# Slot counts for the neighbour-message tiles of layer 0 and the hidden and transposed tiles of layer 1

A Trainium2 kernel in Tile, reviewed for correctness before it was run.

## The reference

~~~python
import numpy as np
import jax
import jax.numpy as jnp
def _softmax(x, axis=-1):
    return jax.nn.softmax(x, axis=axis)
def _gelu(x):
    return jax.nn.gelu(x, approximate=True)
def _silu(x):
    return jax.nn.silu(x)
def _sigmoid(x):
    return jax.nn.sigmoid(x)
def _layernorm(x, axis=-1, eps=1e-5):
    m = jnp.mean(x, axis=axis, keepdims=True)
    v = jnp.var(x, axis=axis, keepdims=True)
    return (x - m) / jnp.sqrt(v + eps)
def _scatter_add(tgt, idx, src, axis=0):
    return tgt.at[idx].add(src)
def _segment_sum(src, seg, n):
    return jax.ops.segment_sum(src, seg, n)
kernel_name = 'mk_adj_preln_d2_adj_256_47933f'
def setup_inputs(seed: int = 0):
    np.random.seed(seed)
    _w = jnp.asarray
    def _rec_inputs():
        import jax
        import jax.numpy as jnp
        _gk = jax.random.key(seed)
        x = 7.22e-05 + 1 * jax.random.normal(jax.random.fold_in(_gk, 1), (128, 128, 256), jnp.float32)
        _a = jax.random.bernoulli(jax.random.fold_in(_gk, 2), 0.125, (128, 128, 128))
        _a = jnp.logical_or(_a, jnp.swapaxes(_a, -1, -2))
        _a = jnp.logical_or(_a, jnp.eye(128, dtype=bool))
        _af = _a.astype(jnp.float32)
        adj = _af
        return x, adj
    x, adj = _rec_inputs()
    def _L0_gnn_setup():
        import jax, jax.numpy as jnp
        import numpy as np
        from jax import lax
        DIM = 256
        EPS = 1e-05
        def _bn(h, g, b, m, v):
            scale = g / jnp.sqrt(v + EPS)
            return h * scale[None, :, None] + (b - m * scale)[None, :, None]
        def _conv1d(h, w, pad):
            return lax.conv_general_dilated(h, w, window_strides=(1,), padding=[(pad, pad)], dimension_numbers=('NCH', 'OIH', 'NCH'))
        key = jax.random.key(seed)
        ks = jax.random.split(key, 16)
        bs, n, d = (16, 2048, DIM)
        s = 0.05
        return {'x': jax.random.normal(ks[0], (bs, n, d), jnp.float32), 'mask': jnp.ones((bs, n, n), jnp.float32), 'w_se': jax.random.normal(ks[1], (3, d), jnp.float32) * s, 'b_se': jnp.zeros((3,), jnp.float32), 'conv1_w': jax.random.normal(ks[2], (d, d, 1), jnp.float32) * s, 'bn1_g': jnp.ones((d,), jnp.float32), 'bn1_b': jnp.zeros((d,), jnp.float32), 'bn1_m': jnp.zeros((d,), jnp.float32), 'bn1_v': jnp.ones((d,), jnp.float32), 'conv2_w': jax.random.normal(ks[3], (d, d, 17), jnp.float32) * s, 'bn2_g': jnp.ones((d,), jnp.float32), 'bn2_b': jnp.zeros((d,), jnp.float32), 'bn2_m': jnp.zeros((d,), jnp.float32), 'bn2_v': jnp.ones((d,), jnp.float32), 'w_msg': jax.random.normal(ks[4], (d, d), jnp.float32) * s, 'b_msg': jnp.zeros((d,), jnp.float32), 'w_ih': jax.random.normal(ks[5], (3 * d, 2 * d), jnp.float32) * s, 'b_ih': jnp.zeros((3 * d,), jnp.float32), 'w_hh': jax.random.normal(ks[6], (3 * d, d), jnp.float32) * s, 'b_hh': jnp.zeros((3 * d,), jnp.float32)}
    _L0_gnn_all = _L0_gnn_setup()
    _L0_gnn_in = {k: v for k, v in _L0_gnn_all.items() if k in ('w_se', 'b_se', 'conv1_w', 'bn1_g', 'bn1_b', 'bn1_m', 'bn1_v', 'conv2_w', 'bn2_g', 'bn2_b', 'bn2_m', 'bn2_v', 'w_msg', 'b_msg', 'w_ih', 'b_ih', 'w_hh', 'b_hh', )}
    del _L0_gnn_all
    def _L1_gnn_setup():
        import jax, jax.numpy as jnp
        import numpy as np
        GROUPS = [list(range(25)), [0, 1, 2, 3, 4, 5, 6, 7, 8], [0, 9, 10, 11, 12, 13, 14], [6, 7, 8, 12, 13, 14], [3, 4, 5, 9, 10, 11]]
        B, N, D_IN, D_HID = (8192, 25, 256, 512)
        def _graph_conv(x, adj, W, b):
            n = adj.shape[-1]
            A = adj + jnp.eye(n, dtype=adj.dtype)
            deg = jnp.sum(A, axis=-1)
            deg_safe = jnp.where(deg == 0, 1.0, deg)
            dinv = jnp.where(deg == 0, 0.0, deg_safe ** (-0.5))
            norm_adj = dinv[:, :, None] * A * dinv[:, None, :]
            support = jnp.einsum('bnd,de->bne', x, W)
            out = jnp.einsum('bnm,bme->bne', norm_adj, support) + b
            return jax.nn.relu(out)
        key = jax.random.key(seed)
        ks = jax.random.split(key, 7)
        s1 = float(np.sqrt(6.0 / (D_IN + D_HID)))
        s2 = float(np.sqrt(6.0 / (D_HID + D_IN)))
        return {'x': jax.random.normal(ks[0], (B, N, D_IN), dtype=jnp.float32), 'adj': jax.random.uniform(ks[1], (B, N, N), dtype=jnp.float32), 'W1': jax.random.uniform(ks[2], (5, D_IN, D_HID), jnp.float32, -s1, s1), 'b1': jnp.zeros((5, D_HID), dtype=jnp.float32), 'W2': jax.random.uniform(ks[3], (5, D_HID, D_IN), jnp.float32, -s2, s2), 'b2': jnp.zeros((5, D_IN), dtype=jnp.float32), 'fusion_w': jnp.ones((5,), dtype=jnp.float32)}
    _L1_gnn_all = _L1_gnn_setup()
    _L1_gnn_in = {k: v for k, v in _L1_gnn_all.items() if k in ('W1', 'b1', 'W2', 'b2', 'fusion_w', )}
    del _L1_gnn_all
    return {
        "x": x,
        "adj": adj,
        "L0_gnn_w_se": _L0_gnn_in["w_se"],
        "L0_gnn_b_se": _L0_gnn_in["b_se"],
        "L0_gnn_conv1_w": _L0_gnn_in["conv1_w"],
        "L0_gnn_bn1_g": _L0_gnn_in["bn1_g"],
        "L0_gnn_bn1_b": _L0_gnn_in["bn1_b"],
        "L0_gnn_bn1_m": _L0_gnn_in["bn1_m"],
        "L0_gnn_bn1_v": _L0_gnn_in["bn1_v"],
        "L0_gnn_conv2_w": _L0_gnn_in["conv2_w"],
        "L0_gnn_bn2_g": _L0_gnn_in["bn2_g"],
        "L0_gnn_bn2_b": _L0_gnn_in["bn2_b"],
        "L0_gnn_bn2_m": _L0_gnn_in["bn2_m"],
        "L0_gnn_bn2_v": _L0_gnn_in["bn2_v"],
        "L0_gnn_w_msg": _L0_gnn_in["w_msg"],
        "L0_gnn_b_msg": _L0_gnn_in["b_msg"],
        "L0_gnn_w_ih": _L0_gnn_in["w_ih"],
        "L0_gnn_b_ih": _L0_gnn_in["b_ih"],
        "L0_gnn_w_hh": _L0_gnn_in["w_hh"],
        "L0_gnn_b_hh": _L0_gnn_in["b_hh"],
        "L1_gnn_W1": _L1_gnn_in["W1"],
        "L1_gnn_b1": _L1_gnn_in["b1"],
        "L1_gnn_W2": _L1_gnn_in["W2"],
        "L1_gnn_b2": _L1_gnn_in["b2"],
        "L1_gnn_fusion_w": _L1_gnn_in["fusion_w"],
    }
def reference(x, adj, L0_gnn_w_se, L0_gnn_b_se, L0_gnn_conv1_w, L0_gnn_bn1_g, L0_gnn_bn1_b, L0_gnn_bn1_m, L0_gnn_bn1_v, L0_gnn_conv2_w, L0_gnn_bn2_g, L0_gnn_bn2_b, L0_gnn_bn2_m, L0_gnn_bn2_v, L0_gnn_w_msg, L0_gnn_b_msg, L0_gnn_w_ih, L0_gnn_b_ih, L0_gnn_w_hh, L0_gnn_b_hh, L1_gnn_W1, L1_gnn_b1, L1_gnn_W2, L1_gnn_b2, L1_gnn_fusion_w):
    import jax
    import jax.numpy as jnp
    def _L0_gnn_ref(x, mask, w_se, b_se, conv1_w, bn1_g, bn1_b, bn1_m, bn1_v, conv2_w, bn2_g, bn2_b, bn2_m, bn2_v, w_msg, b_msg, w_ih, b_ih, w_hh, b_hh):
        import jax, jax.numpy as jnp
        import numpy as np
        from jax import lax
        DIM = 256
        EPS = 1e-05
        def _bn(h, g, b, m, v):
            scale = g / jnp.sqrt(v + EPS)
            return h * scale[None, :, None] + (b - m * scale)[None, :, None]
        def _conv1d(h, w, pad):
            return lax.conv_general_dilated(h, w, window_strides=(1,), padding=[(pad, pad)], dimension_numbers=('NCH', 'OIH', 'NCH'))
        d = x.shape[-1]
        xc = jnp.transpose(x, (0, 2, 1))
        h = _bn(_conv1d(xc, conv1_w, 0), bn1_g, bn1_b, bn1_m, bn1_v)
        h = jax.nn.relu(h)
        h = _bn(_conv1d(h, conv2_w, 8), bn2_g, bn2_b, bn2_m, bn2_v)
        x_conv = jnp.transpose(jax.nn.relu(h + xc), (0, 2, 1))
        s = x @ w_se.T + b_se
        sq = jnp.sum(s * s, axis=-1)
        dist = sq[:, :, None] + sq[:, None, :] - 2.0 * jnp.einsum('bnd,bmd->bnm', s, s)
        A = jnp.exp(-dist) * mask
        msg = jax.nn.relu(x @ w_msg.T + b_msg)
        x_nmp = jnp.einsum('bnm,bmd->bnd', A, msg)
        x_in = jnp.concatenate([x_conv, x_nmp], axis=-1)
        gi = x_in @ w_ih.T + b_ih
        gh = x @ w_hh.T + b_hh
        gi_r, gi_z, gi_n = (gi[..., :d], gi[..., d:2 * d], gi[..., 2 * d:])
        gh_r, gh_z, gh_n = (gh[..., :d], gh[..., d:2 * d], gh[..., 2 * d:])
        r = jax.nn.sigmoid(gi_r + gh_r)
        z = jax.nn.sigmoid(gi_z + gh_z)
        nn_ = jnp.tanh(gi_n + r * gh_n)
        return (1.0 - z) * nn_ + z * x
    def _L1_gnn_ref(x, adj, W1, b1, W2, b2, fusion_w):
        import jax, jax.numpy as jnp
        import numpy as np
        GROUPS = [list(range(25)), [0, 1, 2, 3, 4, 5, 6, 7, 8], [0, 9, 10, 11, 12, 13, 14], [6, 7, 8, 12, 13, 14], [3, 4, 5, 9, 10, 11]]
        B, N, D_IN, D_HID = (8192, 25, 256, 512)
        def _graph_conv(x, adj, W, b):
            n = adj.shape[-1]
            A = adj + jnp.eye(n, dtype=adj.dtype)
            deg = jnp.sum(A, axis=-1)
            deg_safe = jnp.where(deg == 0, 1.0, deg)
            dinv = jnp.where(deg == 0, 0.0, deg_safe ** (-0.5))
            norm_adj = dinv[:, :, None] * A * dinv[:, None, :]
            support = jnp.einsum('bnd,de->bne', x, W)
            out = jnp.einsum('bnm,bme->bne', norm_adj, support) + b
            return jax.nn.relu(out)
        norm_w = jax.nn.softmax(fusion_w)
        fused = jnp.zeros_like(x)
        for g, idx_list in enumerate(GROUPS):
            idx = jnp.asarray(idx_list)
            x_g = x[:, idx, :]
            adj_g = adj[:, idx][:, :, idx]
            h = _graph_conv(x_g, adj_g, W1[g], b1[g])
            out_g = _graph_conv(h, adj_g, W2[g], b2[g])
            fused = fused.at[:, idx, :].add(norm_w[g] * out_g)
        return fused
    h = jnp.maximum(_layernorm(x, axis=-1), 0.0)
    x = x + _L0_gnn_ref(h, adj, L0_gnn_w_se, L0_gnn_b_se, L0_gnn_conv1_w, L0_gnn_bn1_g, L0_gnn_bn1_b, L0_gnn_bn1_m, L0_gnn_bn1_v, L0_gnn_conv2_w, L0_gnn_bn2_g, L0_gnn_bn2_b, L0_gnn_bn2_m, L0_gnn_bn2_v, L0_gnn_w_msg, L0_gnn_b_msg, L0_gnn_w_ih, L0_gnn_b_ih, L0_gnn_w_hh, L0_gnn_b_hh)
    h = jnp.maximum(_layernorm(x, axis=-1), 0.0)
    x = x + _L1_gnn_ref(h, adj, L1_gnn_W1, L1_gnn_b1, L1_gnn_W2, L1_gnn_b2, L1_gnn_fusion_w)
    return x
~~~

## The kernel before

This version deadlocked:

~~~text
DeadlockException: Deadlock detected!
Tile xms1_2525 (needed by I-2526, InstDMACopy from kernel.py::414) is waiting for a slot of tag 'xnmp' of pool 'fr' (bufs=1); all of that tag's slots are held by xms0_2472.
If the tiles on a line above must be live at the same time, raise bufs= for their tag or give some of them another tag.
  line 836, in kernel: with tile.TileContext(nc) as tc:
~~~

~~~python
from contextlib import ExitStack
import numpy as np
import concourse.bass as bass
import concourse.tile as tile
from concourse import mybir
from concourse._compat import with_exitstack
FP = mybir.dt.float32
AF = mybir.ActivationFunctionType
ALU = mybir.AluOpType
PSUM = bass.MemoryType.PSUM
DRAM = bass.MemoryType.DRAM
B, N, D = 128, 128, 256
TAPS, PAD = 17, 8
HID = 512
EPS = 1e-5
P = 128
GB = 4
NQ = B // GB
F = 48
OB = F - TAPS + 1
NB = N // OB
BG = P // NB
BQ = BG // GB
NBAT = B // BG
NF = F // 2 - 1
NSLOT = 72
NPART = 8
CQ, CR = D // 4, D // 16
HB = NB // 2 * F
SB = 16
QS = SB // GB
NBLK = B // SB
GROUPS = [list(range(25)), list(range(9)), [0, 9, 10, 11, 12, 13, 14],
          [6, 7, 8, 12, 13, 14], [3, 4, 5, 9, 10, 11]]
NG = len(GROUPS)
SIZES = [len(g) for g in GROUPS]
OFFS = [sum(SIZES[:i]) for i in range(NG)]
NR = sum(SIZES)
NN = 25
RP = 64
WIDE = 32
def _runs():
    out = []
    for g, nodes in enumerate(GROUPS):
        i = 0
        while i < len(nodes):
            j = i
            while j + 1 < len(nodes) and nodes[j + 1] == nodes[j] + 1:
                j += 1
            out.append((OFFS[g] + i, nodes[i], j - i + 1))
            i = j + 1
    return out
def _fourier():
    fwd = np.zeros((P, F, NB))
    inv = np.zeros((P, OB * NB // 2))
    tap = np.zeros((TAPS, NSLOT))
    i, t = np.arange(OB), np.arange(TAPS)
    for b in range(NB):
        for u in range(F):
            n = OB * b + u - PAD
            if 0 <= n < N:
                fwd[n, 0, b], fwd[n, 1, b] = 1, (-1) ** u
                for f in range(1, NF + 1):
                    th = 2 * np.pi * ((f * u) % F) / F
                    fwd[n, 2 * f, b], fwd[n, 2 * f + 1, b] = np.cos(th), -np.sin(th)
    for b in range(NB // 2):
        s = slice(b * OB, (b + 1) * OB)
        inv[b * F, s], inv[b * F + 1, s] = 1 / F, (-1.0) ** i / F
        for f in range(1, NF + 1):
            th = 2 * np.pi * ((f * i) % F) / F
            inv[b * F + 2 * f, s] = 2 / F * np.cos(th)
            inv[b * F + 2 * f + 1, s] = -2 / F * np.sin(th)
    tap[:, 0], tap[:, 1] = 1, (-1.0) ** t
    for f in range(1, NF + 1):
        th = 2 * np.pi * ((f * t) % F) / F
        vr, vi = np.cos(th), np.sin(th)
        tap[:, 3 * f - 1], tap[:, 3 * f], tap[:, 3 * f + 1] = vr, -(vr + vi), vi - vr
    tap4 = np.zeros((P, NSLOT))
    for r in range(4):
        tap4[32 * r:32 * r + TAPS] = tap
    return fwd.reshape(P, F * NB), inv, tap4
def _constants():
    row_node = [n for g in GROUPS for n in g]
    row_group = [i for i, g in enumerate(GROUPS) for _ in g]
    fwd, inv, tap = _fourier()
    parts = {
        "ident": np.eye(P),
        "ones2": np.kron(np.eye(2), np.ones((RP, RP))),
        "et": np.zeros((P, 2 * RP)),
        "same": np.zeros((P, RP)),
        "diag": np.zeros((P, RP)),
        "e4": np.zeros((P, P)),
        "s2": np.zeros((P, 2 * WIDE)),
        "grp": np.zeros((P, NG)),
        "sgrp": np.zeros((P, 2 * NG)),
        "grpt": np.zeros((P, P)),
        "mhalf": np.full((P, 8), -0.5),
        "fwd": fwd, "inv": inv, "tap": tap,
        "sel": np.zeros((P, P)),
        "emb": np.zeros((P, 12)),
    }
    roles = {0: [(2, 2, 0), (0, 0, 1), (1, 1, 0), (0, 0, 1)],
             1: [(0, 0, -1), (0, 0, 1), (1, 1, 0), (1, 1, 0)],
             2: [(1, 1, 0), (1, 1, 0), (0, 0, -1), (0, 0, 1)]}
    for j in range(GB):
        for role, factors in roles.items():
            for ch in range(3):
                k = WIDE * j + 3 * role + ch
                parts["sel"][ch, k] = 1
                parts["emb"][k] = np.array(factors).T.reshape(-1)
    for r, (n, g) in enumerate(zip(row_node, row_group)):
        for s in range(2):
            k = s * RP + r
            parts["et"][n, k] = 1
            parts["same"][k, [i for i in range(NR) if row_group[i] == g]] = 1
            parts["diag"][k, r] = 1
            for j in (s, s + 2):
                parts["e4"][k, j * WIDE + n] = 1
            parts["s2"][k, s * WIDE + n] = 1
            parts["grp"][k, g] = 1
            parts["sgrp"][k, s * NG + g] = 1
            parts["grpt"][g, k] = 1
    at, o = {}, 0
    for name, a in parts.items():
        at[name] = (o, o + a.shape[1])
        o += a.shape[1]
    return np.concatenate(list(parts.values()), 1).astype(np.float32), at
CONSTS, CAT = _constants()
VECS = [("bn1_g", 2), ("bn1_b", 2), ("bn1_m", 2), ("bn1_v", 2), ("bn2_g", 2), ("bn2_b", 2),
        ("bn2_m", 2), ("bn2_v", 2), ("b_ih", 6), ("b_hh", 6), ("b1", 20), ("b_se", 1)]
VAT, _o = {}, 0
for _n, _k in VECS:
    VAT[_n] = (_o, _o + _k)
    _o += _k
NVEC = _o
class Lane:
    def __init__(self, programs, ahead=1, weight=1.0):
        self.waiting, self.ahead, self.weight = list(programs), ahead, weight
        self.running = []
        self.done = 0.0
    def fill(self, now):
        while self.waiting and len(self.running) < self.ahead:
            self.running.append([self.waiting.pop(0), now])
        return bool(self.running)
    def first(self):
        return min(self.running, key=lambda r: r[1])
class Order:
    def __init__(self):
        self.now = 0.0
    def run(self, *lanes, until=None):
        for lane in lanes:
            lane.done = 0.0
        while True:
            live = [lane for lane in lanes if lane.fill(self.now)]
            if not live or (until is not None and until not in live):
                return
            live.sort(key=lambda lane: lane.done / lane.weight)
            picks = [(lane, lane.first()) for lane in live]
            lane, r = next((p for p in picks if p[1][1] <= self.now),
                           min(picks, key=lambda p: p[1][1]))
            self.now = max(self.now, r[1])
            step = next(r[0], None)
            if step is None:
                lane.running.remove(r)
                continue
            self.now += step[0]
            lane.done += step[0]
            r[1] = self.now + step[1]
@with_exitstack
def kernel_body(ctx: ExitStack, tc: tile.TileContext, x, adj, consts, vecs, w_se, conv1_w,
                    conv2_w, w_msg, b_msg, w_ih, w_hh, W1, W2, b2, fusion_w, out):
    nc = tc.nc
    ctx.enter_context(tc.manual_schedule())
    dr = ctx.enter_context(tc.tile_pool(name="dr", bufs=1, space=DRAM))
    cp = ctx.enter_context(tc.tile_pool(name="cp", bufs=1))
    wp = ctx.enter_context(tc.tile_pool(name="wp", bufs=1))
    io = ctx.enter_context(tc.tile_pool(name="io", bufs=2))
    fr = ctx.enter_context(tc.tile_pool(name="fr", bufs=1))
    f2 = ctx.enter_context(tc.tile_pool(name="f2", bufs=2))
    pacc = ctx.enter_context(tc.tile_pool(name="pacc", bufs=4, space=PSUM))
    ptmp = ctx.enter_context(tc.tile_pool(name="ptmp", bufs=4, space=PSUM))
    hTd = [dr.tile([P, 2, 512], FP, name=f"hTd{q}") for q in range(NQ)]
    wfd = dr.tile([P, NPART, NSLOT, CQ], FP, name="wfd")
    xmd = [dr.tile([P, 2, 512], FP, name=f"xmd{q}") for q in range(BQ)]
    yd = [dr.tile([P, F, D], FP, name=f"yd{b}") for b in range(NBAT)]
    x1d = [dr.tile([SB, WIDE, D], FP, name=f"x1d{b}") for b in range(NBLK)]
    cst = cp.tile([P, CONSTS.shape[1]], FP, name="cst")
    nc.scalar.dma_start(out=cst, in_=consts)
    vec = cp.tile([P, NVEC], FP, name="vec")
    nc.scalar.dma_start(out=vec, in_=vecs)
    def c(name):
        a, b = CAT[name]
        return cst[:, a:b]
    def v(name, i=None):
        a, b = VAT[name]
        return vec[:, a:b] if i is None else vec[:, a + i:a + i + 1]
    ident = c("ident")
    fwd, inv = c("fwd"), c("inv")
    def weight(pool, src, shape, pattern, name, eng, **kw):
        t = pool.tile(shape, FP, name=name)
        eng.dma_start(out=t, in_=src.rearrange(pattern, p=P, **kw))
        return t
    c1w = weight(wp, conv1_w, [P, 2, D], "(k p) o -> p k o", "c1w", nc.scalar)
    wse = weight(wp, w_se, [P, 2, 3], "(k p) o -> p k o", "wse", nc.scalar)
    wmsg = weight(wp, w_msg, [P, 2, D], "(k p) o -> p k o", "wmsg", nc.scalar)
    bmsg = cp.tile([P, D], FP, name="bmsg")
    nc.scalar.dma_start(out=bmsg, in_=b_msg.partition_broadcast(P))
    scl, sft = {}, {}
    brz = cp.tile([P, 4], FP, name="brz")
    brow = cp.tile([P, D], FP, name="brow")
    wse9 = wp.tile([P, 2, WIDE], FP, name="wse9")
    embb = cp.tile([P, 4], FP, name="embb")
    emb = c("emb")
    def layernorm(dst, src, tag):
        st = f2.tile([P, 4, 6], FP, tag=tag + "st", name="st")
        mv = f2.tile([P, 4, 2], FP, tag=tag + "mv", name="mv")
        rs = f2.tile([P, 4], FP, tag=tag + "rs", name="rs")
        for t in range(4):
            nc.vector.bn_stats(st[:, t], src[:, t])
            nc.vector.bn_aggr(mv[:, t], st[:, t])
        nc.vector.tensor_scalar(rs, mv[:, :, 1], EPS, None, op0=ALU.add)
        nc.gpsimd.tensor_tensor(rs, rs, c("mhalf")[:, :4], ALU.pow)
        for t in range(4):
            nc.vector.tensor_scalar(dst[:, t], src[:, t], mv[:, t, 0:1], rs[:, t:t + 1],
                                    op0=ALU.subtract, op1=ALU.mult)
    def fold():
        for bn in ("bn1", "bn2"):
            s = cp.tile([P, 2], FP, name=f"s_{bn}")
            nc.vector.tensor_scalar(s, v(bn + "_v"), EPS, None, op0=ALU.add)
            nc.gpsimd.tensor_tensor(s, s, c("mhalf")[:, :2], ALU.pow)
            nc.vector.tensor_mul(s, s, v(bn + "_g"))
            t = cp.tile([P, 2], FP, name=f"t_{bn}")
            nc.vector.tensor_mul(t, v(bn + "_m"), s)
            nc.vector.tensor_sub(t, v(bn + "_b"), t)
            scl[bn], sft[bn] = s, t
        nc.vector.tensor_add(brz, v("b_ih")[:, 0:4], v("b_hh")[:, 0:4])
        prow = ptmp.tile([P, 4, P], FP, tag="tmp", name="prow")
        for i, a in enumerate((scl["bn1"][:, 0:1], scl["bn1"][:, 1:2], sft["bn1"][:, 0:1],
                               sft["bn1"][:, 1:2])):
            wide = f2.tile([P, P], FP, tag="wide", name=f"wide{i}")
            nc.vector.tensor_copy(wide, a.to_broadcast([P, P]))
            nc.tensor.matmul(prow[:, i], wide, ident, start=True, stop=True)
        nc.vector.tensor_copy(brow, prow[:, 2:4].rearrange("p a c -> p (a c)"))
        for k in range(2):
            nc.vector.tensor_mul(c1w[:, k], c1w[:, k], prow[:, 0:2].rearrange("p a c -> p (a c)"))
        nc.vector.memset(wse9, 0.0)
        for role in range(3):
            nc.vector.tensor_copy(wse9[:, :, 3 * role:3 * role + 3], wse[:, :, :3])
        pbs = ptmp.tile([P, 512], FP, tag="tmp", name="pbs")
        nc.tensor.matmul(pbs[:, :1], c("sel"), v("b_se"), start=True, stop=True)
        bse = cp.tile([P, 1], FP, name="bse")
        nc.vector.tensor_copy(bse, pbs[:, :1])
        nc.vector.scalar_tensor_tensor(embb, emb[:, 4:8], bse, emb[:, 8:12],
                                       op0=ALU.mult, op1=ALU.add)
        yield 1.5, 0.0
    lab = ExitStack()
    ab = lab.enter_context(tc.tile_pool(name="ab", bufs=2, side="right"))
    xf = lab.enter_context(tc.tile_pool(name="xf", bufs=1, side="right"))
    LATE = {}
    X = xf.tile([P, 2, F, P], FP, name="X")
    XA, LOADED, A_DONE, B_DONE, G_DONE, C_DONE = {}, set(), set(), set(), {-1}, set()
    def load_x(t, q):
        for j in range(GB):
            nc.sync.dma_start(out=t[j * WIDE:(j + 1) * WIDE],
                              in_=x[q * GB + j].rearrange("(t n) c -> n t c", n=WIDE))
    def load_xa(q):
        LOADED.add(q)
        XA[q] = ab.tile([P, 4, D], FP, tag="xa", name=f"xa{q}", bufs=3)
        load_x(XA[q], q)
    def stage_a(q):
        while q // BQ and q // BQ - 1 not in B_DONE:
            yield 0.0, 1.0
        for n in (q, q + 1):
            if n not in LOADED and n < NQ and n // BQ == q // BQ:
                load_xa(n)
        yield 0.0, 3.0 if q % BQ == 0 else 0.0
        xn = XA.pop(q)
        layernorm(xn, xn, "a")
        yield 0.0, 8.0
        hT = ab.tile([P, 2, 512], FP, tag="hTa", name=f"hTa{q}")
        for cc in range(2):
            ph = ptmp.tile([P, 4, GB, WIDE], FP, tag="tmp", name=f"ph{q}_{cc}")
            for t in range(4):
                nc.tensor.transpose(ph[:, t].rearrange("p j n -> p (j n)"),
                                    xn[:, t, cc * P:(cc + 1) * P], ident)
            nc.scalar.activation(
                hT[:, cc].rearrange("p (j t n) -> p t j n", j=GB, t=4), ph, AF.Relu)
        yield 0.9, 2.5
        nc.gpsimd.dma_start(out=hTd[q], in_=hT)
        h1 = ab.tile([P, GB, D], FP, tag="h1", name=f"h1{q}")
        for h in range(2):
            pc = ptmp.tile([P, 2, D], FP, tag="tmp", name=f"pc{q}_{h}")
            for i in range(2):
                for k in range(2):
                    nc.tensor.matmul(pc[:, i], hT[:, k, (2 * h + i) * N:(2 * h + i + 1) * N],
                                     c1w[:, k], start=(k == 0), stop=(k == 1))
            s = slice(2 * h, 2 * h + 2)
            nc.vector.tensor_tensor(h1[:, s], pc, brow[:, None, :].to_broadcast([P, 2, D]),
                                    ALU.add)
            nc.gpsimd.tensor_scalar(h1[:, s], h1[:, s], 0.0, None, op0=ALU.max)
            yield 1.75, 2.5 * h
        for h in range(2):
            for k in range(2):
                pf = ptmp.tile([P, 2, D], FP, tag="tmp", name=f"pf{q}_{k}_{h}")
                for i in range(2):
                    nc.tensor.matmul(pf[:, i, :F * NB], h1[:, 2 * h + i, k * P:(k + 1) * P],
                                     fwd, start=True, stop=True)
                g0 = (q % BQ * GB + 2 * h) * NB
                dst = X[:, k, :, g0:g0 + 2 * NB].rearrange("p f (g b) -> p f g b", b=NB)
                src = pf[:, :, :F * NB].rearrange("p g (f b) -> p f g b", b=NB)
                if k == 0:
                    nc.vector.tensor_copy(dst, src)
                else:
                    nc.scalar.activation(dst, src, AF.Copy)
            yield 1.3, 0.0
        A_DONE.add(q)
    def tap_weights():
        mid = ExitStack()
        tw = mid.enter_context(tc.tile_pool(name="tw", bufs=2))
        wts = []
        def load(n):
            wt = tw.tile([P, CR, P], FP, tag="wt", name=f"wt{n}", bufs=3)
            for r in range(4):
                nc.sync.dma_start(out=wt[32 * r:32 * r + 16], in_=conv2_w[n, r, :16])
            nc.sync.dma_start(out=wt[16::32], in_=conv2_w[n, :, 16])
            wts.append(wt)
        for n in range(3):
            load(n)
        yield 0.0, 4.0
        for n in range(NPART):
            ws = tw.tile([P, NSLOT, CQ], FP, tag="ws", name=f"ws{n}")
            for c0, c1 in ((0, 6), (6, 11), (11, 16)):
                pws = [pacc.tile([P, c1 - c0, NSLOT], FP, tag="acc", name=f"pw{n}_{c0}_{r}")
                       for r in range(4)]
                for i in range(c0, c1):
                    for r in range(4):
                        rows = slice(32 * r, 32 * r + TAPS)
                        nc.tensor.matmul(pws[r][:, i - c0], wts[n][rows, i], c("tap")[rows],
                                         start=True, stop=True)
                for r in range(4):
                    dst = ws[:, :, r * CR + c0:r * CR + c1].rearrange("p s c -> p c s")
                    if r == 1:
                        nc.vector.tensor_copy(dst, pws[r])
                    else:
                        nc.scalar.activation(dst, pws[r], AF.Copy)
                yield 1.3, 1.5
            nc.gpsimd.dma_start(out=wfd[:, n], in_=ws)
            if n + 3 < NPART:
                load(n + 3)
        mid.close()
        wg = ctx.enter_context(tc.tile_pool(name="wg", bufs=1, reuse_waits="tile"))
        LATE["wih"] = weight(wg, w_ih, [P, 4, 3 * D], "(k p) o -> p k o", "wih", nc.sync)
        LATE["whh"] = weight(wg, w_hh, [P, 2, 3 * D], "(k p) o -> p k o", "whh", nc.sync)
        LATE["io"] = ctx.enter_context(tc.tile_pool(name="io2", bufs=2, reuse_waits="tile"))
        LATE["xf"] = lab.enter_context(
            tc.tile_pool(name="xw", bufs=3, side="right", reuse_waits="tile"))
    def stage_b(bat):
        while not all(q in A_DONE for q in range(bat * BQ, (bat + 1) * BQ)):
            yield 0.0, 0.5
        while "xf" not in LATE:
            yield 0.0, 0.5
        if bat == 0:
            yield 0.0, 12.0
        WF, xf = {}, LATE["xf"]
        def load_w(f):
            w = WF[f] = xf.tile([P, NPART, 3, CQ], FP, tag="wf", name=f"wf{bat}_{f}")
            a, n = (0, 2) if f == 0 else (3 * f - 1, 3)
            nc.sync.dma_start(out=w[:, :, :n], in_=wfd[:, :, a:a + n])
        XS = {}
        def add_x(f):
            XS[f] = xf.tile([P, 2, P], FP, tag="xs", name=f"xs{bat}_{f}")
            nc.gpsimd.tensor_tensor(XS[f], X[:, :, 2 * f], X[:, :, 2 * f + 1], ALU.add)
        def product(ps, xk, f, s):
            for k in range(2):
                nc.tensor.matmul(ps.rearrange("p (o c) -> p o c", c=CQ), xk(k),
                                 WF[f][:, 4 * k:4 * k + 4, s], start=(k == 0), stop=(k == 1))
        for f in range(2):
            load_w(f)
        add_x(1)
        yield 0.0, 2.0
        late = None
        for f in range(NF + 1):
            if f + 2 <= NF:
                load_w(f + 2)
                add_x(f + 2)
            y = xf.tile([P, 2, D], FP, tag="y", name=f"y{bat}_{f}")
            if f == 0:
                pa = pacc.tile([P, 2, D], FP, tag="acc", name=f"pa{bat}_{f}")
                for s in range(2):
                    product(pa[:, s], lambda k: X[:, k, s], f, s)
                nc.vector.tensor_copy(y, pa)
            else:
                pa = pacc.tile([P, D], FP, tag="acc", name=f"pa{bat}_{f}")
                pb = pacc.tile([P, 2, D], FP, tag="acc", name=f"pb{bat}_{f}")
                xs = XS.pop(f)
                product(pa, lambda k: xs[:, k], f, 0)
                for s, part in ((0, 1), (1, 0)):
                    product(pb[:, s], lambda k: X[:, k, 2 * f + part], f, 1 + s)
                pac = f2.tile([P, D], FP, tag="pac", name=f"pac{bat}_{f}")
                nc.scalar.activation(pac, pa, AF.Copy)
                nc.vector.tensor_tensor(y, pac[:, None, :].to_broadcast([P, 2, D]), pb, ALU.add)
            if late is not None:
                nc.gpsimd.dma_start(out=yd[bat][:, 2 * f - 2:2 * f], in_=late)
            late = y
            yield 1.7 if f == 0 else 2.6, 1.0
        nc.gpsimd.dma_start(out=yd[bat][:, F - 2:F], in_=late)
        B_DONE.add(bat)
    IN, X1, N_DONE = {}, {}, set()
    def load_c(q):
        hT = io.tile([P, 2, 512], FP, tag="hT", name=f"hT{q}")
        nc.sync.dma_start(out=hT, in_=hTd[q])
        if q in N_DONE:
            ad = fr.tile([P, 2, 512], FP, tag="xnmp", name=f"xms{q}")
            nc.sync.dma_start(out=ad, in_=xmd[q])
        else:
            ad = io.tile([P, GB, N], FP, tag="adj", name=f"adj{q}")
            nc.sync.dma_start(out=ad, in_=adj[q * GB:(q + 1) * GB].rearrange("b n m -> n b m"))
        IN[q] = [hT, ad]
    def load_c2(q):
        yt = LATE["io"].tile([HB, 2 * GB, D], FP, tag="yt", name=f"yt{q}")
        x0 = q % BQ * 2 * GB
        nc.sync.dma_start(
            out=yt, in_=yd[q // BQ].rearrange("(x b) f c -> (b f) x c", b=NB // 2)
            [:, x0:x0 + 2 * GB])
        xt = LATE["io"].tile([P, 4, D], FP, tag="xt", name=f"xt{q}")
        load_x(xt, q)
        IN[q] += [yt, xt]
    def neighbours(q, hT, ad, xm):
        pse = ptmp.tile([P, 512], FP, tag="tmp", name=f"pse{q}")
        for k in range(2):
            for j in range(GB):
                nc.tensor.matmul(pse[j * WIDE:(j + 1) * WIDE, :N], wse9[:, k],
                                 hT[:, k, j * N:(j + 1) * N], start=(k == 0), stop=(k == 1))
        ef = fr.tile([P, 4, N], FP, tag="r", name=f"ef{q}")
        for i in range(4):
            if i % 2 == 0:
                nc.vector.tensor_scalar(ef[:, i], pse[:, :N], emb[:, i:i + 1], embb[:, i:i + 1],
                                        op0=ALU.mult, op1=ALU.add)
            else:
                nc.scalar.activation(ef[:, i], pse[:, :N], AF.Identity, scale=emb[:, i:i + 1],
                                     bias=embb[:, i:i + 1])
        lr = fr.tile([P, 2, N], FP, tag="lr", name=f"lr{q}")
        nc.vector.tensor_tensor(lr, ef[:, 0::2], ef[:, 1::2], ALU.mult)
        yield 0.5, 0.0
        msgs = []
        for h in range(2):
            pm = ptmp.tile([P, 2, D], FP, tag="tmp", name=f"pm{q}_{h}")
            for i in range(2):
                j = 2 * h + i
                for k in range(2):
                    nc.tensor.matmul(pm[:, i], hT[:, k, j * N:(j + 1) * N], wmsg[:, k],
                                     start=(k == 0), stop=(k == 1))
            msg = fr.tile([P, 2, D], FP, tag=f"msg{h}", name=f"msg{q}_{h}")
            nc.vector.tensor_tensor(msg, pm, bmsg[:, None, :].to_broadcast([P, 2, D]), ALU.add)
            nc.scalar.activation(msg, msg, AF.Relu)
            msgs.append(msg)
            yield 1.75, 0.0
        pds = [(ptmp, pacc)[i % 2].tile([P, N], FP, tag=("tmp", "acc")[i % 2], name=f"pd{q}_{i}")
               for i in range(GB)]
        pt = ptmp.tile([P, GB, N], FP, tag="tmp", name=f"pt{q}")
        aT = fr.tile([P, GB, N], FP, tag="z", name=f"aT{q}")
        for j in range(GB):
            rows = slice(j * WIDE, (j + 1) * WIDE)
            nc.tensor.matmul(pds[j], lr[rows, 0], lr[rows, 1], start=True, stop=True)
        for j in range(GB):
            nc.tensor.transpose(pt[:, j], ad[:, j], ident)
        for j in range(GB):
            nc.scalar.activation(aT[:, j], pds[j], AF.Exp)
        nc.vector.tensor_mul(aT, aT, pt)
        yield 0.9, 3.0
        for h in range(2):
            px = ptmp.tile([P, 2, 2, N], FP, tag="tmp", name=f"px{q}_{h}")
            for i in range(2):
                for dc in range(2):
                    nc.tensor.matmul(px[:, dc, i], msgs[h][:, i, dc * P:(dc + 1) * P],
                                     aT[:, 2 * h + i], start=True, stop=True)
            nc.vector.tensor_copy(xm[:, :, h * 256:(h + 1) * 256],
                                  px.rearrange("p d i n -> p d (i n)"))
            yield 0.9, 0.0
    def early(q):
        while q not in A_DONE:
            yield 0.0, 0.5
        if q == 0:
            load_c(0)
            yield 0.0, 6.0
        hT, ad = IN.pop(q)
        if q + 1 < BQ and q + 1 in A_DONE:
            load_c(q + 1)
        xm = fr.tile([P, 2, 512], FP, tag="xnmp", name=f"xnmp{q}")
        yield from neighbours(q, hT, ad, xm)
        nc.gpsimd.dma_start(out=xmd[q], in_=xm)
        if q + 1 < BQ and q + 1 not in IN:
            while q + 1 not in A_DONE:
                yield 0.0, 0.5
            load_c(q + 1)
            yield 0.0, 6.0
        N_DONE.add(q)
    def stage_c(q):
        while q - 1 not in G_DONE:
            yield 0.0, 0.5
        if q == 0:
            load_c(0)
            yield 0.0, 4.0
        hT, xm = IN[q][:2]
        if q + 1 < NQ:
            load_c(q + 1)
        if q >= BQ:
            ad, xm = xm, fr.tile([P, 2, 512], FP, tag="xnmp", name=f"xnmp{q}")
            yield from neighbours(q, hT, ad, xm)
        while q // BQ not in B_DONE:
            yield 0.0, 1.0
        if len(IN[q]) == 2:
            load_c2(q)
            yield 0.0, 6.0
        yt, xt = IN.pop(q)[2:]
        xc = fr.tile([P, 2, 512], FP, tag="xc", name=f"xc{q}")
        for co in range(2):
            pc = pacc.tile([P, 512], FP, tag="acc", name=f"pi{q}_{co}")
            for a in range(2 * GB):
                nc.tensor.matmul(pc[:, a * 64:(a + 1) * 64], yt[:, a, co * P:(co + 1) * P],
                                 inv[:HB], start=True, stop=True)
            nc.vector.scalar_tensor_tensor(xc[:, co], pc, scl["bn2"][:, co:co + 1], hT[:, co],
                                           op0=ALU.mult, op1=ALU.add)
            nc.scalar.activation(xc[:, co], xc[:, co], AF.Relu, bias=sft["bn2"][:, co:co + 1])
            yield 1.75, 0.0
        if q + 1 < NQ and (q + 1) // BQ in B_DONE:
            load_c2(q + 1)
        xin = [(2, xm[:, 0]), (3, xm[:, 1]), (0, xc[:, 0]), (1, xc[:, 1])]
        wih, whh = LATE["wih"], LATE["whh"]
        go = fr.tile([P, 2, 512], FP, tag="go", name=f"go{q}")
        def gate(ps, col, ih, hh):
            ops = []
            if hh:
                ops += [(whh[:, k, col:col + P], hT[:, k]) for k in range(2)]
            if ih:
                ops += [(wih[:, i, col:col + P], a) for i, a in xin]
            for i, (w, a) in enumerate(ops):
                nc.tensor.matmul(ps, w, a, start=(i == 0), stop=(i == len(ops) - 1))
        for dc in range(2):
            pr = pacc.tile([P, 512], FP, tag="acc", name=f"pr{q}_{dc}")
            gate(pr, dc * P, True, True)
            r = fr.tile([P, 512], FP, tag="r", name=f"r{q}_{dc}")
            nc.scalar.activation(r, pr, AF.Sigmoid, bias=brz[:, dc:dc + 1])
            yield 5.2, 0.0
            ph = pacc.tile([P, 512], FP, tag="acc", name=f"pg{q}_{dc}")
            gate(ph, 2 * D + dc * P, False, True)
            nc.vector.scalar_tensor_tensor(r, ph, v("b_hh", 4 + dc), r, op0=ALU.add, op1=ALU.mult)
            yield 1.75, 0.0
            pn = pacc.tile([P, 512], FP, tag="acc", name=f"pn{q}_{dc}")
            gate(pn, 2 * D + dc * P, True, False)
            nc.vector.tensor_add(r, r, pn)
            nc.scalar.activation(r, r, AF.Tanh, bias=v("b_ih", 4 + dc))
            yield 3.45, 0.0
            pz = pacc.tile([P, 512], FP, tag="acc", name=f"pz{q}_{dc}")
            gate(pz, D + dc * P, True, True)
            z = fr.tile([P, 512], FP, tag="z", name=f"z{q}_{dc}")
            nc.scalar.activation(z, pz, AF.Sigmoid, bias=brz[:, 2 + dc:3 + dc])
            d = fr.tile([P, 512], FP, tag="d", name=f"d{q}_{dc}")
            nc.gpsimd.tensor_sub(d, hT[:, dc], r)
            nc.gpsimd.tensor_mul(d, d, z)
            pat = "p (j t n) -> p t j n"
            nc.gpsimd.tensor_add(go[:, dc].rearrange("p (t j n) -> p t j n", t=4, j=GB),
                                 d.rearrange(pat, j=GB, t=4), r.rearrange(pat, j=GB, t=4))
            if dc:
                G_DONE.add(q)
            yield 5.2, 5.5 * dc
        direct = X1.get(q // QS)
        for h in range(2):
            po = ptmp.tile([P, 2, D], FP, tag="tmp", name=f"po{q}_{h}")
            for i in range(2):
                t = 2 * h + i
                for dc in range(2):
                    nc.tensor.transpose(po[:, i, dc * P:(dc + 1) * P],
                                        go[:, dc, t * P:(t + 1) * P], ident)
            if h == 0 and direct is not None:
                nc.vector.tensor_add(direct[:, q % QS], xt[:, 0], po[:, 0])
                nc.vector.tensor_add(xt[:, 1], xt[:, 1], po[:, 1])
            else:
                nc.vector.tensor_add(xt[:, 2 * h:2 * h + 2], xt[:, 2 * h:2 * h + 2], po)
        yield 0.9, 1.5
        for j in range(GB):
            rows = xt[j * WIDE:(j + 1) * WIDE]
            g = q * GB + j
            if direct is None:
                nc.gpsimd.dma_start(out=x1d[g // SB][g % SB], in_=rows[:, 0])
            nc.gpsimd.dma_start(out=out[g, WIDE:].rearrange("(t n) c -> n t c", n=WIDE),
                                in_=rows[:, 1:4])
        C_DONE.add(q)
    S, B1_DONE, P_DONE, Y_DONE = {}, set(), set(), set()
    def setup_1():
        while NBAT - 1 not in B_DONE:
            yield 0.0, 1.0
        lab.close()
        pool = S["pool"] = ctx.enter_context(
            tc.tile_pool(name="l1", bufs=1, side="right", reuse_waits="tile"))
        S["pool2"] = ctx.enter_context(
            tc.tile_pool(name="l2", bufs=2, side="right", reuse_waits="tile"))
        b2s = pool.tile([NG, D], FP, name="b2s")
        nc.sync.dma_start(out=b2s, in_=b2)
        fus = pool.tile([P, NG], FP, name="fus")
        nc.sync.dma_start(out=fus, in_=fusion_w.partition_broadcast(P))
        S["w1"] = weight(pool, W1, [P, 5, 2, HID], "g (k p) o -> p g k o", "w1", nc.sync)
        S["w2"] = weight(pool, W2, [P, 5, 4, D], "g (k p) o -> p g k o", "w2", nc.sync)
        at2 = S["at2"] = [pool.tile([P, SB // 2, 2, RP], FP, name=f"at2{i}") for i in range(2)]
        r4 = S["r4"] = [pool.tile([P, QS, GB, NR], FP, name=f"r4{i}") for i in range(2)]
        S["yz"] = pool.tile([P, 2, SB, RP], FP, name="yz")
        S["b1"] = pool.tile([NN, SB, RP], FP, name="b1")
        for t in (*at2, *r4, S["yz"], S["b1"]):
            nc.gpsimd.memset(t, 0.0)
        yield 0.0, 12.0
        fmx = pool.tile([P, 1], FP, name="fmx")
        nc.vector.reduce_max(fmx, fus, axis=mybir.AxisListType.X)
        nc.vector.tensor_scalar(fus, fus, fmx, None, op0=ALU.subtract)
        nc.scalar.activation(fus, fus, AF.Exp)
        fsm = pool.tile([P, 1], FP, name="fsm")
        nc.vector.reduce_sum(fsm, fus, axis=mybir.AxisListType.X)
        nc.vector.reciprocal(fsm, fsm)
        nc.vector.tensor_scalar(fus, fus, fsm, None, op0=ALU.mult)
        nc.vector.tensor_mul(fus, fus, c("grp"))
        wrow = pool.tile([P, 1], FP, name="wrow")
        nc.vector.reduce_sum(wrow, fus, axis=mybir.AxisListType.X)
        s2w = S["s2w"] = pool.tile([P, 2 * WIDE], FP, name="s2w")
        nc.vector.tensor_scalar(s2w, c("s2"), wrow, None, op0=ALU.mult)
        b2row = S["b2row"] = pool.tile([P, D], FP, name="b2row")
        pb2 = ptmp.tile([P, 512], FP, tag="tmp", name="pb2")
        nc.tensor.matmul(pb2[:, :D], c("grpt")[:NG], b2s, start=True, stop=True)
        nc.vector.tensor_copy(b2row, pb2[:, :D])
        last = NBLK - 1
        X1[last] = S["pool2"].tile([P, QS, D], FP, tag="x1l", name=f"x1_{last}", bufs=1)
        P_DONE.add(-1)
        B1_DONE.add(-1)
        Y_DONE.add(-1)
        yield 0.5, 0.0
    def rows_of_x(blk, wait=True):
        ready = all(q in C_DONE for q in range(blk * QS, (blk + 1) * QS))
        if blk in S or not (wait or ready and blk - 1 in Y_DONE):
            return
        while not (all(q in C_DONE for q in range(blk * QS, (blk + 1) * QS))
                   and blk - 1 in Y_DONE):
            yield 0.0, 0.5
        if blk not in X1:
            load_x1(blk)
            yield 0.0, 6.0
        pool2 = S["pool2"]
        x1h = S[blk] = pool2.tile([P, QS, D], FP, tag="x1h", name=f"x1h{blk}", bufs=1)
        layernorm(x1h, X1[blk], "b")
        nc.gpsimd.tensor_scalar(x1h, x1h, 0.0, None, op0=ALU.max)
        yield 0.0, 8.0 if wait else 0.0
    def load_x1(blk):
        X1[blk] = S["pool2"].tile([P, QS, D], FP, tag="x1", name=f"x1_{blk}")
        for j in range(GB):
            nc.sync.dma_start(out=X1[blk][j * WIDE:(j + 1) * WIDE],
                              in_=x1d[blk].rearrange("(q j) n c -> j n q c", j=GB)[j])
    def prepare(blk):
        while not (blk - 1 in P_DONE and blk - 2 in {-2, *B1_DONE}):
            yield 0.0, 1.0
        pool, pool2, b1 = S["pool"], S["pool2"], S["b1"]
        at2, r4 = S["at2"][blk % 2], S["r4"][blk % 2]
        aj = pool2.tile([NN, SB, NN], FP, tag="aj", name=f"aj{blk}")
        nc.sync.dma_start(out=aj, in_=adj[blk * SB:(blk + 1) * SB, :NN, :NN]
                          .rearrange("b n m -> n b m"))
        if blk not in X1 and all(q in C_DONE for q in range(blk * QS, (blk + 1) * QS)):
            load_x1(blk)
        yield 0.0, 4.0
        for r, n, w in _runs():
            nc.gpsimd.tensor_tensor(b1[:, :, r:r + w], aj[:, :, n:n + w],
                                    ident[:NN, None, n:n + w].to_broadcast([NN, SB, w]),
                                    ALU.add)
        dg = pool2.tile([NN, SB, NG], FP, tag="dg", name=f"dg{blk}")
        for g in range(NG):
            nc.vector.reduce_sum(dg[:, :, g], b1[:, :, OFFS[g]:OFFS[g] + SIZES[g]],
                                 axis=mybir.AxisListType.X)
        yield 0.0, 7.0
        pa = ptmp.tile([P, SB // 2, RP], FP, tag="tmp", name=f"pa{blk}")
        for p in range(SB // 2):
            nc.tensor.matmul(pa[:, p], b1[:, 2 * p:2 * p + 2, :].rearrange("n s r -> n (s r)"),
                             c("et")[:NN, :RP], start=True, stop=True)
        ac = pool.tile([P, SB // 2, RP], FP, tag="ac", name=f"ac{blk}")
        nc.vector.tensor_mul(ac, pa, c("same")[:, None, :].to_broadcast([P, SB // 2, RP]))
        pdg = ptmp.tile([P, SB // 2, 2, NG], FP, tag="tmp", name=f"pdg{blk}")
        nc.tensor.matmul(pdg.rearrange("p a s g -> p (a s g)"), c("et")[:NN],
                         dg.rearrange("n b g -> n (b g)"), start=True, stop=True)
        dsel = pool.tile([P, SB // 2, 2 * NG], FP, tag="dsel", name=f"dsel{blk}")
        nc.vector.tensor_mul(dsel, pdg.rearrange("p a s g -> p a (s g)"),
                             c("sgrp")[:, None, :].to_broadcast([P, SB // 2, 2 * NG]))
        dm = pool.tile([P, SB // 2], FP, tag="dm", name=f"dm{blk}")
        zo = pool.tile([P, SB // 2], FP, tag="zo", name=f"zo{blk}")
        nc.vector.reduce_sum(dm, dsel, axis=mybir.AxisListType.X)
        nc.vector.tensor_scalar(zo, dm, 0.0, None, op0=ALU.is_equal)
        nc.vector.tensor_add(dm, zo, dm)
        nc.gpsimd.tensor_tensor(dm, dm, c("mhalf"), ALU.pow)
        nc.gpsimd.tensor_mul(zo, zo, dm)
        nc.gpsimd.tensor_sub(dm, dm, zo)
        yield 2.0, 3.0
        yield from rows_of_x(blk, wait=False)
        dd = pool.tile([P, SB // 2, RP], FP, tag="dd", name=f"dd{blk}")
        nc.vector.tensor_mul(dd, c("diag")[:, None, :].to_broadcast([P, SB // 2, RP]),
                             dm[:, :, None].to_broadcast([P, SB // 2, RP]))
        nc.vector.tensor_mul(ac, ac, dm[:, :, None].to_broadcast([P, SB // 2, RP]))
        yield 0.0, 3.0
        pg = ptmp.tile([P, SB // 2, RP], FP, tag="tmp", name=f"pg{blk}")
        nc.tensor.matmul(pg, c("ones2"), dd, start=True, stop=True)
        nc.vector.tensor_mul(ac, ac, pg)
        yield 0.9, 2.0
        for s in range(2):
            nc.gpsimd.tensor_copy(at2[s * RP:(s + 1) * RP, :, s, :], ac[s * RP:(s + 1) * RP])
        pr4 = ptmp.tile([P, QS, 2, RP], FP, tag="tmp", name=f"pr4{blk}")
        nc.tensor.matmul(pr4.rearrange("p q a r -> p (q a) r"), c("e4"), ac,
                         start=True, stop=True)
        for j in range(GB):
            s = slice(j * WIDE, (j + 1) * WIDE)
            nc.vector.tensor_copy(r4[s, :, j, :], pr4[s, :, j // 2, :NR])
        yield 0.9, 0.0
        yield from rows_of_x(blk)
        P_DONE.add(blk)
    def block(blk):
        while not (blk in P_DONE and blk - 1 in B1_DONE):
            yield 0.0, 0.5
        pool, yz, b2row, s2w = S["pool"], S["yz"], S["b2row"], S["s2w"]
        w1, w2, at2, r4 = S["w1"], S["w2"], S["at2"][blk % 2], S["r4"][blk % 2]
        x1, x1h = X1.pop(blk), S.pop(blk)
        for q in range(QS):
            py = ptmp.tile([P, 2, GB, NR], FP, tag="tmp", name=f"py{blk}_{q}")
            for cc in range(2):
                nc.tensor.matmul(py[:, cc], x1h[:, q, cc * P:(cc + 1) * P],
                                 r4[:, q].rearrange("p j r -> p (j r)"), start=True, stop=True)
            nc.vector.tensor_copy(yz[:, 0, q * GB:(q + 1) * GB, :NR], py[:, 0])
            nc.scalar.activation(yz[:, 1, q * GB:(q + 1) * GB, :NR], py[:, 1], AF.Copy)
            yield 0.75, 0.0 if q < QS - 1 else 1.5
        Y_DONE.add(blk)
        hs = {}
        def first(g):
            n, o = SIZES[g], OFFS[g]
            hh = hs[g] = pool.tile([P, 4, SB, n], FP, tag="hh", name=f"hh{blk}_{g}", bufs=2)
            for m in range(4):
                ph = pacc.tile([P, SB, n], FP, tag="acc", name=f"ph1{blk}_{g}_{m}")
                for k in range(2):
                    nc.tensor.matmul(ph, w1[:, g, k, m * P:(m + 1) * P],
                                     yz[:, k, :, o:o + n], start=(k == 0), stop=(k == 1))
                nc.scalar.activation(hh[:, m], ph, AF.Relu, bias=v("b1", g * 4 + m))
        def second(g):
            n, o = SIZES[g], OFFS[g]
            for cc in range(2):
                pz = pacc.tile([P, SB, n], FP, tag="acc", name=f"pz1{blk}_{g}_{cc}")
                for m in range(4):
                    nc.tensor.matmul(pz, w2[:, g, m, cc * P:(cc + 1) * P], hs[g][:, m],
                                     start=(m == 0), stop=(m == 3))
                nc.vector.tensor_copy(yz[:, cc, :, o:o + n], pz)
        for g in range(NG + 1):
            if g < NG:
                first(g)
                yield 5.5 if g == 0 else 1.95, 0.0
            if g:
                second(g - 1)
                yield 5.5 if g == 1 else 1.95, 0.0 if g < NG else 1.0
        zts = {}
        def turn(q):
            pz = ptmp.tile([P, 2, D], FP, tag="tmp", name=f"pzt{blk}_{q}")
            for a in range(2):
                for cc in range(2):
                    b0 = q * GB + 2 * a
                    nc.tensor.transpose(
                        pz[:, a, cc * P:(cc + 1) * P],
                        yz[:, cc, b0:b0 + 2, :].rearrange("p s r -> p (s r)"), ident)
            zt = zts[q] = pool.tile([P, 2, D], FP, tag="zt", name=f"zt{blk}_{q}", bufs=4)
            nc.scalar.activation(zt, pz, AF.Copy)
        def gather(q):
            zt = zts[q]
            pg2 = ptmp.tile([P, 2, D], FP, tag="tmp", name=f"pg2{blk}_{q}")
            for a in range(2):
                nc.tensor.matmul(pg2[:, a], at2[:, 2 * q + a].rearrange("p s r -> p (s r)"),
                                 zt[:, a], start=True, stop=True)
            nc.vector.tensor_tensor(zt, pg2, b2row[:, None, :].to_broadcast([P, 2, D]), ALU.add)
            nc.scalar.activation(zt, zt, AF.Relu)
        def fuse(q):
            zt = zts.pop(q)
            pf = ptmp.tile([P, D], FP, tag="tmp", name=f"pfu{blk}_{q}")
            for a in range(2):
                nc.tensor.matmul(pf[a * 2 * WIDE:(a + 1) * 2 * WIDE], s2w, zt[:, a],
                                 start=True, stop=True)
            nc.vector.tensor_add(x1[:, q], x1[:, q], pf)
        for q in range(QS):
            turn(q)
            yield 0.45, 0.2
        for q in range(QS):
            gather(q)
            yield 0.9, 0.2
        B1_DONE.add(blk)
        for q in range(QS):
            fuse(q)
            yield 0.5, 0.0 if q < QS - 1 else 1.0
        for j in range(GB):
            nc.gpsimd.dma_start(
                out=out[blk * SB:(blk + 1) * SB, :WIDE].rearrange("(q j) n c -> j n q c", j=GB)[j],
                in_=x1[j * WIDE:(j + 1) * WIDE])
    order = Order()
    load_xa(0)
    order.run(Lane([stage_a(q) for q in range(BQ)] + [stage_b(0)], ahead=2),
              Lane([fold(), tap_weights()] + [early(q) for q in range(BQ)]))
    first, second = [], [setup_1()]
    for bat in range(1, NBAT):
        first += [stage_a(q) for q in range(bat * BQ, (bat + 1) * BQ)] + [stage_b(bat)]
    for blk in range(NBLK):
        second += [prepare(blk), block(blk)]
    groups = Lane([stage_c(q) for q in range(NQ)], ahead=2)
    side = Lane(first, ahead=2, weight=0.5)
    order.run(groups, side, until=side)
    order.run(groups, Lane(second, ahead=2, weight=0.4))
def _columns(a):
    return a.reshape(-1, P).T
def kernel(**inputs):
    import concourse.bacc as _bacc
    from concourse.bass_utils import run_bass_kernel_spmd as _run
    i0 = {k[len("L0_gnn_"):]: np.asarray(a) for k, a in inputs.items() if k.startswith("L0_gnn_")}
    i1 = {k[len("L1_gnn_"):]: np.asarray(a) for k, a in inputs.items() if k.startswith("L1_gnn_")}
    vecs = np.zeros((P, NVEC), np.float32)
    for n, _ in VECS:
        a, b = VAT[n]
        if n == "b_se":
            vecs[:3, a] = i0[n]
        else:
            vecs[:, a:b] = _columns((i0[n] if n in i0 else i1[n]).reshape(-1))
    arrays = {
        "x": np.asarray(inputs["x"]), "adj": np.asarray(inputs["adj"]), "consts": CONSTS,
        "vecs": vecs, "w_se": i0["w_se"].T, "conv1_w": i0["conv1_w"][:, :, 0].T,
        "conv2_w": i0["conv2_w"].reshape(4, 4, CR, 2, P, TAPS).transpose(3, 0, 1, 5, 2, 4)
        .reshape(NPART, 4, TAPS, CR, P), "w_msg": i0["w_msg"].T, "b_msg": i0["b_msg"],
        "w_ih": i0["w_ih"].T, "w_hh": i0["w_hh"].T, "W1": i1["W1"], "W2": i1["W2"],
        "b2": i1["b2"], "fusion_w": i1["fusion_w"],
    }
    arrays = {f"in_{k}": np.ascontiguousarray(a) for k, a in arrays.items()}
    nc = _bacc.Bacc("TRN2", target_bir_lowering=False, num_devices=1)
    args = [nc.dram_tensor(k, a.shape, mybir.dt.from_np(a.dtype), kind="ExternalInput").ap()
            for k, a in arrays.items()]
    args.append(nc.dram_tensor("out", (B, N, D), FP, kind="ExternalOutput").ap())
    with tile.TileContext(nc) as tc:
        kernel_body(tc, *args)
    r = _run(nc, [arrays], core_ids=[0])
    return r.results[0]["out"]
~~~

## The change

The previous build stopped because the next group's reloaded `xnmp` tile needed a slot while the current group's tile was still in use, so the tag now gets two slots at all three places that allocate it. That costs 4 KiB per partition in `fr`. To pay for it, the one large hidden tile of layer 1 (25 nodes) gets its own single-slot tag, so the rotating `hh` pair shrinks to the 9-node size, and `zt` gives up one slot. Arithmetic and instruction order stay as they were.

~~~diff
--- before.py
+++ after.py
@@ -409,9 +409,9 @@
     def load_c(q):
         hT = io.tile([P, 2, 512], FP, tag="hT", name=f"hT{q}")
         nc.sync.dma_start(out=hT, in_=hTd[q])
         if q in N_DONE:
-            ad = fr.tile([P, 2, 512], FP, tag="xnmp", name=f"xms{q}")
+            ad = fr.tile([P, 2, 512], FP, tag="xnmp", name=f"xms{q}", bufs=2)
             nc.sync.dma_start(out=ad, in_=xmd[q])
         else:
             ad = io.tile([P, GB, N], FP, tag="adj", name=f"adj{q}")
             nc.sync.dma_start(out=ad, in_=adj[q * GB:(q + 1) * GB].rearrange("b n m -> n b m"))
@@ -485,9 +485,9 @@
             yield 0.0, 6.0
         hT, ad = IN.pop(q)
         if q + 1 < BQ and q + 1 in A_DONE:
             load_c(q + 1)
-        xm = fr.tile([P, 2, 512], FP, tag="xnmp", name=f"xnmp{q}")
+        xm = fr.tile([P, 2, 512], FP, tag="xnmp", name=f"xnmp{q}", bufs=2)
         yield from neighbours(q, hT, ad, xm)
         nc.gpsimd.dma_start(out=xmd[q], in_=xm)
         if q + 1 < BQ and q + 1 not in IN:
             while q + 1 not in A_DONE:
@@ -504,9 +504,9 @@
         hT, xm = IN[q][:2]
         if q + 1 < NQ:
             load_c(q + 1)
         if q >= BQ:
-            ad, xm = xm, fr.tile([P, 2, 512], FP, tag="xnmp", name=f"xnmp{q}")
+            ad, xm = xm, fr.tile([P, 2, 512], FP, tag="xnmp", name=f"xnmp{q}", bufs=2)
             yield from neighbours(q, hT, ad, xm)
         while q // BQ not in B_DONE:
             yield 0.0, 1.0
         if len(IN[q]) == 2:
@@ -730,9 +730,10 @@
         Y_DONE.add(blk)
         hs = {}
         def first(g):
             n, o = SIZES[g], OFFS[g]
-            hh = hs[g] = pool.tile([P, 4, SB, n], FP, tag="hh", name=f"hh{blk}_{g}", bufs=2)
+            hh = hs[g] = pool.tile([P, 4, SB, n], FP, tag="hh0" if g == 0 else "hh",
+                                   name=f"hh{blk}_{g}", bufs=1 if g == 0 else 2)
             for m in range(4):
                 ph = pacc.tile([P, SB, n], FP, tag="acc", name=f"ph1{blk}_{g}_{m}")
                 for k in range(2):
                     nc.tensor.matmul(ph, w1[:, g, k, m * P:(m + 1) * P],
@@ -761,9 +762,9 @@
                     b0 = q * GB + 2 * a
                     nc.tensor.transpose(
                         pz[:, a, cc * P:(cc + 1) * P],
                         yz[:, cc, b0:b0 + 2, :].rearrange("p s r -> p (s r)"), ident)
-            zt = zts[q] = pool.tile([P, 2, D], FP, tag="zt", name=f"zt{blk}_{q}", bufs=4)
+            zt = zts[q] = pool.tile([P, 2, D], FP, tag="zt", name=f"zt{blk}_{q}", bufs=3)
             nc.scalar.activation(zt, pz, AF.Copy)
         def gather(q):
             zt = zts[q]
             pg2 = ptmp.tile([P, 2, D], FP, tag="tmp", name=f"pg2{blk}_{q}")
~~~

## The check

The check is the build for the chip, then a run in the instruction-level simulator with its race detector on. The run must end, and the outputs must be finite and agree with the reference within bounds. The ways it can end:

A. it passes
B. a data race: two accesses to the same memory (SBUF, PSUM or DRAM) that nothing orders, a PSUM bank conflict among them
C. a semaphore race: a wait that different increments can meet, or an increment or clear that is not ordered with a wait and can change what the wait sees
D. deadlock or hang: instructions wait on each other for ever, whether the build finds the cycle, the simulator stops, or the run times out
E. NaN or inf turns up in an output or on the way
F. wrong values: finite, but they differ from the reference by more than the check allows
G. a read of memory that was never written or still holds another tile's data, or an access out of bounds
H. the build refuses the kernel: no space, an operand or instruction that the hardware rules do not allow, or a check of the builder such as low-precision accumulation
I. the chip stops the program with an error

## The review, before the run

**Ordering model.** The body enters `tc.manual_schedule()`. The earlier failure shows what that means. `xms1` waited for `xms0`, although the gates that finish with `xms0` do not depend on `xms1`. A scheduler free to reorder would have run those gates first. So the emitted order stands on each engine, and a slot may not be requested ahead of work on the same engine that has to run before the old holder is released.

**`xnmp`, two slots.**
- In `early(q)`, `xnmp{q}` reuses the slot of `xnmp{q-2}`. Its last reader, the DMA to `xmd`, is already emitted.
- In `stage_c(q)`, `load_c(q + 1)` makes `xms{q+1}` live beside `xms{q}`, which is two tiles.
- `stage_c(q+1)` waits on `while q - 1 not in G_DONE`, and `G_DONE.add(q)` follows the last gate. `xms{q+2}` therefore finds `xms{q}` finished.
- At q=7 the next load takes the `adj` path. From q=8 there is one `xnmp{q}` per group.
- The reported deadlock is closed, and all three sites agree on `bufs=2`.

**`hh0` / `hh`.** The emission order is first(0), first(1), second(0), first(2), second(1), and so on. At most two of g=1..4 are live, since `hh_3` is requested after second(1). `hh0` is requested again only in the next block, after second(0). The largest size in `hh` is 9 nodes, so 4·16·9·4 = 2304 B. This is safe.

**SBUF space.**
- `fr` grows by 4096 B.
- `hh` goes from 2·6400 to 6400 + 2·2304, saving 1792 B. `zt` saves 2048 B. The net growth is 256 B.
- The layer-1 phase is the tightest. About 98.8 kB sits on the left (`cp`, `wp`, `io`, `fr`, `f2`, `wg`, `io2`) and about 112.5 kB on the right (`l1`, `l2`), roughly 211,360 B in total.
- The Trainium skill's SBUF page gives about 208 KiB usable, which is 212,992 B. It fits, narrowly.
- With four `zt` slots it would need about 213,400 B, which explains the cut.
- The batch phase with `X`, `ab` and `xw` is about 204 kB and fits.

**`zt`, three slots.** This is the place that deserves the least trust. QS = SB // GB = 16 // 4 = 4. The block emits three separate loops:
- `turn(q)` for q = 0..3, each allocating `zt{blk}_{q}` and first writing it with `nc.scalar.activation(zt, pz, AF.Copy)`;
- `gather(q)` for q = 0..3, which rewrites the same tile in place;
- `fuse(q)` for q = 0..3, where `zt = zts.pop(q)` is read for the last time.

No `fuse` is emitted before all four turns, so four tiles are live together.

Block 0 then runs as follows:
- `zt0_0`, `zt0_1` and `zt0_2` take the three slots.
- ScalarE's next write in this block is the copy into `zt0_3`. It needs `zt0_0` released, so it needs the matmuls of `fuse(0)`.
- `fuse(0)` needs the Relu of `gather(0)`, `nc.scalar.activation(zt, zt, AF.Relu)`. That instruction is also on ScalarE and is emitted after the `zt0_3` copy.

The cycle is copy `zt0_3` → release of `zt0_0` → `fuse(0)` → Relu `zt0_0` → behind copy `zt0_3`. Interleaving with `prepare` or `stage_c` cannot break it, because yields never reorder steps inside one generator. Even if order held only per engine, both ends are in ScalarE's queue. No line moves `gather(0)` or `fuse(0)` ahead of `turn(3)`.

**Other checks.** The `io` tags `hT` and `adj` rotate safely with two slots under the `G_DONE` gate. The four `ptmp` banks are enough for `turn` on their own. Shapes, matmul flags, dtypes and numerics are unchanged by this edit. Races are not the concern, since Tile generates the waits and the build should stop while placing `zt0_3`.

Chances: A 2%, B 0.5%, C 0.5%, D 93%, E 0.5%, F 1%, G 0.5%, H 2%, I 0%.

Forecast: D

## The result

The version deadlocked.

~~~text
DeadlockException: Deadlock detected!
Tile zt0_3_8928 (needed by I-8929, InstActivation from kernel.py::767) is waiting for a slot of tag 'zt' of pool 'l1' (bufs=3); all of that tag's slots are held by zt0_0_8907, zt0_1_8914, zt0_2_8921.
Tile x1_2_9088 (needed by I-9089, InstDMACopy from kernel.py::652) is waiting for a slot of tag 'x1' of pool 'l2' (bufs=2); all of that tag's slots are held by x1_0_8267, x1_1_8430.
If the tiles on a line above must be live at the same time, raise bufs= for their tag or give some of them another tag.
  line 837, in kernel: with tile.TileContext(nc) as tc:
~~~

## The repair

A later version passed the same check. Against the failing version:

~~~diff
--- before.py
+++ after.py
@@ -780,16 +780,12 @@
                 nc.tensor.matmul(pf[a * 2 * WIDE:(a + 1) * 2 * WIDE], s2w, zt[:, a],
                                  start=True, stop=True)
             nc.vector.tensor_add(x1[:, q], x1[:, q], pf)
-        for q in range(QS):
-            turn(q)
-            yield 0.45, 0.2
-        for q in range(QS):
-            gather(q)
-            yield 0.9, 0.2
-        B1_DONE.add(blk)
-        for q in range(QS):
-            fuse(q)
-            yield 0.5, 0.0 if q < QS - 1 else 1.0
+        for what, q in ((turn, 0), (turn, 1), (turn, 2), (gather, 0), (gather, 1), (fuse, 0),
+                        (turn, 3), (gather, 2), (fuse, 1), (gather, 3), (fuse, 2), (fuse, 3)):
+            what(q)
+            if (what, q) == (gather, QS - 1):
+                B1_DONE.add(blk)
+            yield {turn: 0.45, gather: 0.9, fuse: 0.5}[what], 0.5
         for j in range(GB):
             nc.gpsimd.dma_start(
                 out=out[blk * SB:(blk + 1) * SB, :WIDE].rearrange("(q j) n c -> j n q c", j=GB)[j],
~~~

## Why

**The lines.** `QS = SB // GB` is 16 // 4 = 4. The change sets `bufs=3` on tag `zt`, while the end of `block` still emits three full loops: `turn(q)` for four q, then `gather(q)` for four q, then `fuse(q)` for four q. Each `turn` requests a new tile. The last reader of a tile is the matmul in `fuse(q)`. So four tiles must be live together, in three slots.

**Code order.** The holders `zt0_0`, `zt0_1` and `zt0_2` come from `turn(0)` to `turn(2)` of block 0. The waiter `zt0_3` comes next, from `turn(3)`. Only after that come the four gathers, then the fuses.

The tool's numbers agree. The four `zt` tiles are 8907, 8914, 8921 and 8928, seven apart. One `turn` makes a `pz` tile, four transposes, a `zt` tile and a copy, which is seven if tiles and instructions share one counter. On that count, nothing was emitted between the turns.

**The cycle.**
- The copy `nc.scalar.activation(zt, pz, AF.Copy)` into `zt0_3` waits for a slot.
- A slot comes free only after `fuse(0)`, `fuse(1)` or `fuse(2)`.
- Each of those needs the matching gather's `nc.scalar.activation(zt, zt, AF.Relu)`.
- That Relu stands behind the waiting copy on ScalarE. The body enters `tc.manual_schedule()`, and the outcome fits an order that is kept as written.

**The second line.** `x1_0` and `x1_1` are older tiles. The waiter `x1_2` is loaded by `load_x1` for block 2, and `prepare(2)` starts only once `B1_DONE` holds 0, so after block 0's `gather(3)` in the code. `x1_0` is freed after block 0's fuses and its output DMAs, which sit behind the `zt` cycle. This wait follows from the first. The repair leaves tag `x1` at two slots and passes.

**The repair.** The cure is the new sequence of `turn`, `gather` and `fuse`. `(fuse, 0)` now precedes `(turn, 3)`, so after three turns one tile is finished before the fourth is requested. Within a block at most three are live, and three slots suffice here, as the passing run shows. The wait's cause is gone, so this is a cure.

`B1_DONE.add(blk)` still comes right after the last gather, when every `turn` has read `yz` and every `gather` has read `at2`. Its new form only keeps that meaning. The yield delays of 0.5 are hints to `Order` and do not free a slot within a block.

**What the earlier edits did.** The new report has no `xnmp` line, and the passing version keeps two slots there, so the first deadlock is closed. The `hh0` split is also kept and does no harm.

**Not settled.** Setting `bufs=4` again with the old loops would also remove this cycle (not run). It costs 2048 B more per partition, and no run shows whether that fits beside the second `xnmp` slot.

## On a chip

The build stops with the exception, so no program reaches a chip. If the same order and waits were emitted, ScalarE would wait on work queued behind itself; the Trainium skill's page "Debugging Trainium Hangs" lists an unsatisfiable set of waits as a cause of hangs, so this would be a real hang and not an objection of the checker alone (not run).

## The review in hindsight

The review was right in letter, tile and cycle. The deciding step was to write out the three loops and compare the last reader with the last request: "No `fuse` is emitted before all four turns, so four tiles are live together." It then noted that yields do not reorder the steps of one generator, which ruled out a rescue by interleaved generators, and that both ends of the wait stand in ScalarE's queue, so the cycle holds even if order is kept only per engine.

It did not foresee the `x1` line. That needed no separate finding, as the wait lies downstream of `zt`.

One statement went further than the runs show: "With four `zt` slots it would need about 213,400 B, which explains the cut." No run tests that total. The narrower claim, that the new sizes fit, is supported, since the later version passes with the same tile sizes and slot counts.

## What to carry to other kernels

When a slot count is cut to save space, count how many tiles of that tag are requested before the first one's last reader is emitted. Loops split by phase (all produce, all transform, all consume) that request a tile on every trip ask, in code order, for as many slots as there are trips. With fewer slots, check whether the write that waits for a slot stands, in an order that is kept, ahead of work that must run before a slot is freed, as the copy into `zt0_3` stands ahead of the Relu here. One way out is to interleave the phases so that a consumer comes before the next request, as the repair does with `(fuse, 0)` ahead of `(turn, 3)`. When a deadlock report lists several tiles, start with the one whose holders are released only by code after the waiter; the other lines may be consequences.
